# Output tail: the last residual adds, the engine that runs them, and the semaphore that releases the output stores

A Trainium2 kernel in raw Bass, reviewed for correctness before it was run.

## The reference

~~~python
import numpy as np
import jax
import jax.numpy as jnp
def _softmax(x, axis=-1):
    return jax.nn.softmax(x, axis=axis)
def _gelu(x):
    return jax.nn.gelu(x, approximate=True)
def _silu(x):
    return jax.nn.silu(x)
def _sigmoid(x):
    return jax.nn.sigmoid(x)
def _layernorm(x, axis=-1, eps=1e-05):
    m = jnp.mean(x, axis=axis, keepdims=True)
    v = jnp.var(x, axis=axis, keepdims=True)
    return (x - m) / jnp.sqrt(v + eps)
def _scatter_add(tgt, idx, src, axis=0):
    return tgt.at[idx].add(src)
def _segment_sum(src, seg, n):
    return jax.ops.segment_sum(src, seg, n)
kernel_name = 'mk_adaln_d1_jaxref_r8_d3ca7a'
def setup_inputs(seed: int=0):
    np.random.seed(seed)
    _w = jnp.asarray
    def _L0_attn_setup():
        import jax, jax.numpy as jnp
        import numpy as np
        B, T, IN_DIM, EMB = (8, 256, 128, 128)
        NEG_INF = -1e+30
        key = jax.random.key(seed)
        ks = jax.random.split(key, 7)
        s = 1.0 / np.sqrt(IN_DIM)
        return {'x': jax.random.normal(ks[0], (B, T, IN_DIM), dtype=jnp.float32), 'Wq': jax.random.normal(ks[1], (IN_DIM, EMB), dtype=jnp.float32) * s, 'bq': jax.random.normal(ks[2], (EMB,), dtype=jnp.float32) * 0.01, 'Wk': jax.random.normal(ks[3], (IN_DIM, EMB), dtype=jnp.float32) * s, 'bk': jax.random.normal(ks[4], (EMB,), dtype=jnp.float32) * 0.01, 'Wv': jax.random.normal(ks[5], (IN_DIM, EMB), dtype=jnp.float32) * s, 'bv': jax.random.normal(ks[6], (EMB,), dtype=jnp.float32) * 0.01}
    _L0_attn_in = _L0_attn_setup()
    def _L0_ffn_setup():
        import jax, jax.numpy as jnp
        import numpy as np
        B, S, H = (2, 128, 128)
        DFF = 256
        E = 8
        TOPK = 2
        def _expert_ffn(x, w1, b1, w2, b2, wg, bg, w3, b3):
            x1 = jnp.einsum('bsh,hf->bsf', x, w1) + b1
            x2 = jnp.einsum('bsh,hf->bsf', x, w2) + b2
            z = x1 * x2
            s = jax.nn.silu(jnp.einsum('bsf,fg->bsg', z, wg) + bg)
            return jnp.einsum('bsg,gh->bsh', s, w3) + b3
        key = jax.random.key(seed)
        ks = jax.random.split(key, 12)
        sc = 0.02
        return {'x': jax.random.normal(ks[0], (B, S, H), jnp.float32), 'gate_w': jax.random.normal(ks[1], (H, E), jnp.float32) * sc, 'gate_b': jnp.zeros((E,), jnp.float32), 'w1': jax.random.normal(ks[2], (E, H, DFF), jnp.float32) * sc, 'b1': jnp.zeros((E, DFF), jnp.float32), 'w2': jax.random.normal(ks[3], (E, H, DFF), jnp.float32) * sc, 'b2': jnp.zeros((E, DFF), jnp.float32), 'wg': jax.random.normal(ks[4], (E, DFF, DFF), jnp.float32) * sc, 'bg': jnp.zeros((E, DFF), jnp.float32), 'w3': jax.random.normal(ks[5], (E, DFF, H), jnp.float32) * sc, 'b3': jnp.zeros((E, H), jnp.float32)}
    _L0_ffn_in = _L0_ffn_setup()
    _L0_c = _w((lambda *s: np.random.randn(*s).astype(np.float32) * 0.05)(4, 128))
    _L0_wmod = _w((lambda *s: np.random.randn(*s).astype(np.float32) * 0.05)(128, 6 * 128) * 128 ** (-0.5))
    _d = {'L0_attn_x': _L0_attn_in['x'], 'L0_attn_Wq': _L0_attn_in['Wq'], 'L0_attn_bq': _L0_attn_in['bq'], 'L0_attn_Wk': _L0_attn_in['Wk'], 'L0_attn_bk': _L0_attn_in['bk'], 'L0_attn_Wv': _L0_attn_in['Wv'], 'L0_attn_bv': _L0_attn_in['bv'], 'L0_ffn_gate_w': _L0_ffn_in['gate_w'], 'L0_ffn_gate_b': _L0_ffn_in['gate_b'], 'L0_ffn_w1': _L0_ffn_in['w1'], 'L0_ffn_b1': _L0_ffn_in['b1'], 'L0_ffn_w2': _L0_ffn_in['w2'], 'L0_ffn_b2': _L0_ffn_in['b2'], 'L0_ffn_wg': _L0_ffn_in['wg'], 'L0_ffn_bg': _L0_ffn_in['bg'], 'L0_ffn_w3': _L0_ffn_in['w3'], 'L0_ffn_b3': _L0_ffn_in['b3'], 'L0_c': _L0_c, 'L0_wmod': _L0_wmod}
    _x0 = _d['L0_attn_x']
    _d['L0_attn_x'] = jax.random.normal(jax.random.fold_in(jax.random.key(seed), 1), (4, 512, 128), dtype=_x0.dtype)
    del _x0
    return _d
def reference(L0_attn_x, L0_attn_Wq, L0_attn_bq, L0_attn_Wk, L0_attn_bk, L0_attn_Wv, L0_attn_bv, L0_ffn_gate_w, L0_ffn_gate_b, L0_ffn_w1, L0_ffn_b1, L0_ffn_w2, L0_ffn_b2, L0_ffn_wg, L0_ffn_bg, L0_ffn_w3, L0_ffn_b3, L0_c, L0_wmod):
    def _L0_attn_ref(x, Wq, bq, Wk, bk, Wv, bv):
        import jax, jax.numpy as jnp
        import numpy as np
        B, T, IN_DIM, EMB = (8, 256, 128, 128)
        NEG_INF = -1e+30
        q = x @ Wq + bq
        k = x @ Wk + bk
        v = x @ Wv + bv
        scale = jnp.asarray(EMB, x.dtype) ** 0.5
        scores = jnp.einsum('btd,bsd->bts', q, k) / scale
        Tq = scores.shape[-2]
        causal = jnp.tril(jnp.ones((Tq, Tq), dtype=bool))
        scores = jnp.where(causal, scores, jnp.asarray(NEG_INF, scores.dtype))
        m = jnp.max(scores, axis=(-2, -1), keepdims=True)
        e = jnp.exp(scores - m)
        w = e / jnp.sum(e, axis=(-2, -1), keepdims=True)
        return jnp.einsum('bts,bsd->btd', w, v)
    def _L0_ffn_ref(x, gate_w, gate_b, w1, b1, w2, b2, wg, bg, w3, b3):
        import jax, jax.numpy as jnp
        import numpy as np
        B, S, H = (2, 128, 128)
        DFF = 256
        E = 8
        TOPK = 2
        def _expert_ffn(x, w1, b1, w2, b2, wg, bg, w3, b3):
            x1 = jnp.einsum('bsh,hf->bsf', x, w1) + b1
            x2 = jnp.einsum('bsh,hf->bsf', x, w2) + b2
            z = x1 * x2
            s = jax.nn.silu(jnp.einsum('bsf,fg->bsg', z, wg) + bg)
            return jnp.einsum('bsg,gh->bsh', s, w3) + b3
        logits = jnp.einsum('bsh,he->bse', x, gate_w) + gate_b
        topv, topi = jax.lax.top_k(logits, TOPK)
        probs = jax.nn.softmax(topv, axis=-1)
        out = jnp.zeros_like(x)
        for e in range(E):
            we = jnp.sum(probs * (topi == e), axis=-1)
            y = _expert_ffn(x, w1[e], b1[e], w2[e], b2[e], wg[e], bg[e], w3[e], b3[e])
            out = out + we[..., None] * y
        return out
    x = L0_attn_x
    mod = (_silu(L0_c) @ L0_wmod).reshape(L0_c.shape[0], 6, 1, -1)
    sa, ca, ga, sb, cb, gb = (mod[:, 0], mod[:, 1], mod[:, 2], mod[:, 3], mod[:, 4], mod[:, 5])
    ga = (2 * (ga >= 0) - 1) * jnp.maximum(jnp.abs(ga), 0.25)
    gb = (2 * (gb >= 0) - 1) * jnp.maximum(jnp.abs(gb), 0.25)
    h = _layernorm(x, axis=-1) * (1 + ca) + sa
    x = x + ga * _L0_attn_ref(h, L0_attn_Wq, L0_attn_bq, L0_attn_Wk, L0_attn_bk, L0_attn_Wv, L0_attn_bv)
    h = _layernorm(x, axis=-1) * (1 + cb) + sb
    x = x + gb * _L0_ffn_ref(h, L0_ffn_gate_w, L0_ffn_gate_b, L0_ffn_w1, L0_ffn_b1, L0_ffn_w2, L0_ffn_b2, L0_ffn_wg, L0_ffn_bg, L0_ffn_w3, L0_ffn_b3)
    return x
_drawn_inputs = setup_inputs
def setup_inputs(seed=0):
    import zlib
    import numpy as np
    out = dict(_drawn_inputs(seed))
    spreads = {'L0_ffn_gate_b': (0.0, 0.609),
     'L0_ffn_b1': (0.0, 0.8),
     'L0_ffn_b2': (0.0, 0.8),
     'L0_ffn_bg': (0.0, 0.8),
     'L0_ffn_b3': (0.0, 1.42)}
    factors = {'L0_attn_Wq': 8.0,
     'L0_attn_bq': 200.0,
     'L0_attn_Wk': 8.0,
     'L0_attn_bk': 64.0,
     'L0_attn_Wv': 8.0,
     'L0_attn_bv': 200.0,
     'L0_ffn_gate_w': 3.661,
     'L0_ffn_w1': 8.0,
     'L0_ffn_w2': 8.0,
     'L0_ffn_wg': 8.0,
     'L0_ffn_w3': 8.0,
     'L0_c': 2.991,
     'L0_wmod': 3.088}
    for name, (base, spread) in spreads.items():
        noise = np.random.default_rng([zlib.crc32(name.encode()), seed]).standard_normal(out[name].shape)
        drawn = base * np.exp(spread * noise) if base else spread * noise
        out[name] = jnp.asarray(drawn.astype(out[name].dtype))
    for name, factor in factors.items():
        out[name] = (out[name] * factor).astype(out[name].dtype)
    return out
~~~

## The kernel before

This version passed the check below.

Parts that the change does not touch are left out, as marked.

~~~python
from contextlib import ExitStack
import concourse.bass as bass
from concourse import mybir
ALU = mybir.AluOpType
ACT = mybir.ActivationFunctionType
AX_X = mybir.AxisListType.X
F32 = mybir.dt.float32
F32R = mybir.dt.float32r
BF16 = mybir.dt.bfloat16
I32 = mybir.dt.int32
U32 = mybir.dt.uint32
P = 128
RING = 3
NEG = -1e30
EPS = 1e-5
def adaln_block(nc, x_in, wq_in, bq_in, wk_in, bk_in, wv_in, bv_in, gate_w_in, gate_b_in,
                w1_in, b1_in, w2_in, b2_in, wg_in, bg_in, w3_in, b3_in, c_in, wmod_in, out):
    B, T, D = x_in.shape
    E, _, F = w1_in.shape
    assert D == P and T % P == 0 and E == 8 and F == 2 * P
    J = T // P
    NB = B * J
    FC = F // P
    K2 = 2
    NR = NB * K2
    NT = (B * T * K2) // P + E - 1
    NT += -NT % RING
    NBIAS = 3 * F + D
    SCALE = 1.0 / float(D) ** 0.5
    SCORE_AT = [0, 512, 1024, 896]
    SCORES = 1280
    assert J == 4 and T == 512
    gate_rows = nc.dram_tensor("gate_rows", (B, 2, D), F32).ap()
    h2_rows = nc.dram_tensor("h2_rows", (B * T, 2 * D), F32).ap()
    y_rows = nc.dram_tensor("y_rows", (NR * P, D), F32).ap()
# ... lines 36 to 41 left out
    with ExitStack() as ctx:
        def sb(name, shape, dt=F32):
            return ctx.enter_context(nc.sbuf_tensor(name, shape, dt))
        def sem(name):
            return ctx.enter_context(nc.semaphore(name))
        psum = ctx.enter_context(nc.psum_tensor("psum", [P, 8, 512], F32))
# ... lines 48 to 78 left out
        BIAS_AT = W3_AT + FC * D
        REC = BIAS_AT + NBIAS
# ... lines 81 to 114 left out
        topi = sb("topi", [P, NB, E], U32)
        topf = sb("topf", [P, NB, K2])
        gap = sb("gap", [P, NB])
        gap_e = sb("gap_e", [P, NB])
        den = sb("den", [P, NB])
        prob = sb("prob", [P, K2, NB])
        chosen = sb("chosen", [P, NB, K2, E])
        member = sb("member", [P, NB + 1, E], BF16)
        cnt_i = sb("cnt_i", [P, E], I32)
# ... lines 124 to 126 left out
        tiles_at = sb("tiles_at", [P, E])
        pos_c = sb("pos_c", [P, NB, K2, E])
        rank_i = sb("rank_i", [P, NR], I32)
        rank_tile = sb("rank_tile", [P, NR], I32)
        tile_at = sb("tile_at", [P, NR])
        tile_bf = sb("tile_bf", [P, NR], BF16)
        lane_i = sb("lane_i", [P, NR], I32)
        lane_f = sb("lane_f", [P, NR])
        lane_hot = sb("lane_hot", [P, NR, P], BF16)
        tile_hot = ex[:, 0:NR * NT // 2].bitcast(BF16).rearrange("p (n t) -> p n t", t=NT)
        row_val = norms[:, :, :, :, :].rearrange("p a b j d -> p (a b j d)")[:, 0:NR * NT].bitcast(BF16) \
            .rearrange("p (n a t) -> p n a t", a=2, t=NT)
        te_cmp = att[0:1].rearrange("p j d -> p (j d)")[:, 0:NT * E].rearrange("p (t e) -> p t e", e=E)
        te_f = sb("te_f", [1, NT])
        te = sb("te", [1, NT], I32)
        row_lo = sb("row_lo", [P, NT])
        row_i = sb("row_i", [P, NT], I32)
        tok_a = sb("tok_a", [P, NT], I32)
        tok_b = sb("tok_b", [P, NT], I32)
        tok_i = sb("tok_i", [P, NT], I32)
        xg = sb("xg", [P, RING, 2 * P])
        xt = sb("xt", [P, 2 * P], F32R)
        x12 = h2t
        gs = att[:].rearrange("p j d -> p (j d)")[:, 0:F]
        z = sb("z", [P, F])
        zt_hi = sb("zt_hi", [P, F], F32R)
        zt_lo = sb("zt_lo", [P, F], F32R)
        s = sb("s", [P, F])
        st = sb("st", [P, F])
# ... lines 156 to 213 left out
        h2_ready = sem("h2_ready")
        h2_stored = [sem(f"h2_stored{n}") for n in range(2)]
        x2t_ps_ready = sem("x2t_ps_ready")
        h2t_ready = sem("h2t_ready")
# ... lines 218 to 223 left out
        lane_ready = sem("lane_ready")
        tile_hot_ready = sem("tile_hot_ready")
        row_p_ready = sem("row_p_ready")
        pool_hot_ready = sem("pool_hot_ready")
# ... lines 228 to 230 left out
        rows_idx_ready = sem("rows_idx_ready")
        gathered = [sem(f"gathered{r}") for r in range(RING)]
        scattered = [sem(f"scattered{r}") for r in range(RING)]
        m_xt_ps = sem("m_xt_ps")
        m_xt = sem("m_xt")
        m_up_ps = sem("m_up_ps")
        m_x12 = sem("m_x12")
        m_z = sem("m_z")
        m_zt_ps = sem("m_zt_ps")
        m_zt_hi = sem("m_zt_hi")
        m_zt_lo = sem("m_zt_lo")
        m_g_ps = sem("m_g_ps")
        m_gs = sem("m_gs")
        m_s = sem("m_s")
        m_st_ps = sem("m_st_ps")
        m_st = sem("m_st")
        m_y_ps = sem("m_y_ps")
        m_y = sem("m_y")
        y_loaded = [sem(f"y_loaded{b}") for b in range(B)]
        weighted = sem("weighted")
        mixed = sem("mixed")
        gated = sem("gated")
        last_gated = sem("last_gated")
        out_ready = sem("out_ready")
        pool_out_ready = sem("pool_out_ready")
        out_stored = sem("out_stored")
        rec_all = rec[:, :, :].rearrange("p e n -> p (e n)")
        h2t_v = h2t[:].rearrange("p (j d) -> p j d", j=J)
        w3 = rec[:, :, W3_AT:BIAS_AT].bitcast(F32)
        ysb = raw[:, :].rearrange("p (n d) -> p n d", d=D)
        PASS = 2 * RING
        FIRST = RING + 1
        LANES_POOL = 13
        NCH = 4
        CH = E // NCH
        def att_of(b):
            return (att[:], h2t_v)[b % 2]
        def turned2_in(b):
            return 7 if b < B - 1 else 3
        def weights(n):
            es = slice(n % NCH * CH, n % NCH * CH + CH)
            full = raw[:, :].rearrange("p (e n) -> p e n", e=E)[:, es]
            hi, lo = (W12_HI, W12_LO) if n < NCH else (WG_HI, WG_LO)
            return full, rec[:, es, hi:hi + 2 * F], rec[:, es, lo:lo + 2 * F]
        block = ctx.enter_context(nc.Block())
        @block.sync
        def _(sp):
            sp.dma_start(c_sb[:], c_in).then_inc(c_loaded, 16)
            sp.dma_start(x[:, 0], x_v[:, 0]).then_inc(x_loaded[0], 16)
            sp.dma_start(wmod[:], wmod_in).then_inc(wmod_loaded, 16)
            for b in range(1, B):
                sp.dma_start(x[:, b], x_v[:, b]).then_inc(x_loaded[b], 16)
            for n, w in enumerate((wq_in, wk_in)):
                sp.dma_start(wqk[:, n], w).then_inc(wqkv_loaded, 16)
            sp.dma_start(wv[:], wv_in).then_inc(wqkv_loaded, 16)
            with nc.allow_non_contiguous_dma("one value to each partition"):
                for n, w in enumerate((bq_in, bk_in)):
                    sp.dma_start(bqk[:, n:n + 1], col(w)).then_inc(small_loaded, 16)
            sp.dma_start(bv_bc[:], row(bv_in).to_broadcast([P, D])).then_inc(small_loaded, 16)
            sp.dma_start(gate_w[:], gate_w_in).then_inc(small_loaded, 16)
            sp.dma_start(gate_b[:], row(gate_b_in).to_broadcast([P, E])).then_inc(small_loaded, 16)
            sp.wait_ge(gates_ready, 1)
            sp.dma_start(gate_rows, gates[:]).then_inc(gates_stored, 16)
            raw12 = raw[:, :].rearrange("p (e t f) -> p e t f", e=E, t=2)
            sp.dma_start(raw12[:, :, 0], w1_in.rearrange("e h f -> h e f")).then_inc(w12_loaded, 16)
            sp.dma_start(raw12[:, :, 1], w2_in.rearrange("e h f -> h e f")).then_inc(w12_loaded, 16)
            sp.wait_ge(gates_stored, 16)
            for n, g in enumerate((ga, gb)):
                sp.dma_start(g[:], gate_rows[:, n].unsqueeze(0).to_broadcast([P, B, D])).then_inc(gates_loaded, 16)
            at = BIAS_AT
            for b_in in (b1_in, b2_in, bg_in, b3_in):
                n = b_in.shape[1]
                sp.dma_start(rec[:, :, at:at + n].bitcast(F32), b_in.unsqueeze(0).to_broadcast([P, E, n])) \
                    .then_inc(bias_loaded, 16)
                at += n
            w3_v = w3_in.rearrange("e (c p) d -> p c e d", c=FC)
            for n in range(FC):
                sp.dma_start(w3[:, :, n * D:n * D + D], w3_v[:, n]).then_inc(w3_loaded, 16)
            sp.wait_ge(w_hi_ready, NCH)
            sp.wait_ge(w_lo_ready, NCH)
            rawg = raw[:, :].rearrange("p (e c g) -> p e c g", c=FC, e=E)
            wg_v = wg_in.rearrange("e (c p) g -> p c e g", c=FC)
            for n in range(FC):
                sp.dma_start(rawg[:, :, n], wg_v[:, n]).then_inc(wg_loaded, 16)
            for b in range(B):
                sp.wait_ge(h2_ready, b + 1)
                sp.dma_start(h2_v[:, b], h2[:].rearrange("p j a d -> p j (a d)").bitcast(F32)).then_inc(h2_stored[b % 2], 16)
            for r in range(RING):
                sp.wait_ge(scattered[r], 16 * (NT // RING))
            for b in range(B):
                n = J * K2
                sp.dma_start(ysb[:, b * n:b * n + n], y_v[:, b * n:b * n + n]).then_inc(y_loaded[b], 16)
            for b in range(B):
                if b == B - 2:
                    sp.wait_ge(pool_out_ready, 1)
                else:
                    sp.wait_ge(out_ready, b + 1 if b < B - 2 else b)
                sp.dma_start(out_v[:, b], x[:, b]).then_inc(out_stored, 16)
            sp.wait_ge(out_stored, 16 * B)
        @block.gpsimd
        def _(pool):
            steps = [0]
            def done(ins):
                steps[0] += 1
                ins.then_inc(const_step, 1)
                pool.wait_ge(const_step, steps[0])
            nc.gpsimd.memset(eps_col[:], EPS)
            nc.gpsimd.memset(ones[:], 1.0)
            done(nc.gpsimd.memset(ident[:], 0.0))
            done(nc.gpsimd.affine_select(out=ident[:], in_=ident[:], compare_op=ALU.not_equal, fill=1.0, base=0,
                                         pattern=[[-1, P]], channel_multiplier=1))
            nc.gpsimd.memset(ones_bf[:], 1.0)
            done(nc.gpsimd.memset(causal[:], 0.0))
            done(nc.gpsimd.tensor_copy(ident_bf[:], ident[:]))
            nc.gpsimd.affine_select(out=causal[:], in_=causal[:], compare_op=ALU.is_ge, fill=NEG, base=0,
                                    pattern=[[1, P]], channel_multiplier=-1)
            nc.gpsimd.affine_select(out=before[:], in_=ones_bf[:], compare_op=ALU.is_gt, fill=0.0, base=0,
                                    pattern=[[1, P]], channel_multiplier=-1).then_inc(consts_ready, 1)
            nc.gpsimd.iota(iota_i[:], pattern=[[1, P]], base=0, channel_multiplier=0)
            nc.gpsimd.iota(part_i[:], pattern=[[0, 1]], base=0, channel_multiplier=1)
            done(nc.gpsimd.iota(kb_i[:], pattern=[[1, NR]], base=1, channel_multiplier=0))
            nc.gpsimd.tensor_copy(iota_f[:], iota_i[:])
            nc.gpsimd.tensor_copy(iota_bf[:], iota_i[:])
            nc.gpsimd.tensor_copy(part_f[:], part_i[:])
            nc.gpsimd.tensor_scalar(kb_bf[:], kb_i[:], float(P), None, ALU.mult).then_inc(iota_ready, 1)
            def weights_lo(n):
                pool.wait_ge(w12_loaded if n < NCH else wg_loaded, 32)
                pool.wait_ge(w_hi_ready, n + 1)
                full, hi, lo = weights(n)
                nc.gpsimd.tensor_tensor(lo, full, hi.bitcast(F32), ALU.subtract).then_inc(w_lo_ready, 1)
            counts = [0]
            def refine1(first, last, ready):
# ... lines 363 to 365 left out
                def then(ins):
                    counts[0] += 1
                    ins.then_inc(norm1_step, 1)
                    pool.wait_ge(norm1_step, counts[0])
                pool.wait_ge(var1_ready, ready)
                pool.wait_ge(rs1_ready, ready)
                then(nc.gpsimd.tensor_scalar(even, mv1[:, :, 1], EPS, None, ALU.add))
                then(nc.gpsimd.tensor_tensor(odd, even, guess, ALU.mult))
                then(nc.gpsimd.tensor_tensor(even, odd, guess, ALU.mult))
                then(nc.gpsimd.tensor_scalar(odd, even, -0.5, 1.5, ALU.mult, ALU.add))
                then(nc.gpsimd.tensor_tensor(rstd[:, 0, rows], odd, guess, ALU.mult))
                then(nc.gpsimd.tensor_tensor(even, mv1[:, :, 0], rstd[:, 0, rows], ALU.mult))
                then(nc.gpsimd.tensor_scalar(nmr[:, 0, rows], even, -1.0, None, ALU.mult))
            def normalise1(b):
                if b >= 2:
                    pool.wait_ge(xt_ps_ready, b - 1)
                for j in range(J):
                    n = b * J + j
                    ins = nc.gpsimd.tensor_scalar(xn[:, b % 2, j], x[:, b, j], rstd[:, 0, n:n + 1], nmr[:, 0, n:n + 1],
                                             ALU.mult, ALU.add)
                ins.then_inc(xn_ready, 1)
            refine1(1, 2, 2)
# ... lines 388 to 393 left out
            def gather(t):
                if t >= RING:
                    pool.wait_ge(m_xt_ps, t - RING + 1)
                nc.gpsimd.indirect_dma_start(
                    xg[:, t % RING], None, h2_rows,
                    bass.IndirectOffsetOnAxis(tok_i[:, t:t + 1].bitcast(U32), axis=0)).then_inc(gathered[t % RING], 16)
            def scatter(t):
                pool.wait_ge(m_y, t + 1)
                nc.gpsimd.indirect_dma_start(
                    y_rows, bass.IndirectOffsetOnAxis(row_i[:, t:t + 1].bitcast(U32), axis=0),
                    y[:, t % RING], None, bounds_check=NR * P - 1, oob_is_err=False).then_inc(scattered[t % RING], 16)
            pool.wait_ge(lane_ready, 1)
            for n in range(LANES_POOL):
                ins = nc.gpsimd.tensor_scalar(lane_hot[:, n], iota_bf[:], lane_f[:, n:n + 1], None, ALU.is_equal)
            ins.then_inc(pool_hot_ready, 1)
            pool.wait_ge(rows_idx_ready, 1)
            for n in range(2):
                pool.wait_ge(h2_stored[n], 16 * (B // 2))
            ahead = RING + 3
            for t in range(ahead):
                gather(t)
            for t in range(NT):
                if t + ahead < NT:
                    gather(t + ahead)
                scatter(t)
            for b in range(B - 1):
                pool.wait_ge(mixed, b + 1)
                nc.gpsimd.tensor_tensor(att_of(b), att_of(b), gb[:, b].unsqueeze(1).to_broadcast([P, J, P]),
                                        ALU.mult).then_inc(gated, 1)
            pool.wait_ge(gated, B - 1)
            nc.gpsimd.tensor_tensor(x[:, B - 2], att_of(B - 2), x[:, B - 2], ALU.add).then_inc(pool_out_ready, 1)
        class Expert:
            def __init__(self, engine):
                self.engine = engine
                self.regs = [engine.alloc_register(f"rec_of_tile{r}") for r in range(PASS)]
                self.held = {}
            def load(self, n, t):
                n %= PASS
                self.engine.reg_load(self.regs[n], te[0:1, bass.ds(t, 1)])
                self.held[n] = self.engine.snap(self.regs[n], min_val=0, max_val=(E - 1) * REC)
            def hold(self, n):
                for back in range(4):
                    r = (n - back) % PASS
                    self.held[r] = self.engine.snap(self.regs[r], min_val=0, max_val=(E - 1) * REC)
            def cut(self, n, at, size):
                return rec_all[:, bass.ds(self.held[n % PASS] + at, size)]
        def pipeline(engine, step):
            last = NT // RING - 1
            at = lambda turn, slot: (turn % 2) * RING + slot
            every = (True, True, True, True, True)
            step(-1, at(-1, 1), True, True, False, False, False)
            step(-1, at(-1, 2), True, True, True, False, False)
            step(0, at(0, 0), True, True, True, True, False)
            step(0, at(0, 1), *every)
            step(0, at(0, 2), *every)
# ... lines 449 to 462 left out
        def _(act):
# ... lines 464 to 475 left out
            def ht_take(b):
                act.wait_ge(xt_ps_ready, b + 1)
                if b == 0:
                    act.wait_ge(mod_ready, 1)
                else:
                    act.wait_ge(v_ps_ready, b)
                for h in (ht_hi, ht):
# ... lines 483 to 495 left out
            def weights_hi(n):
                act.wait_ge(w12_loaded if n < NCH else wg_loaded, 32)
                full, hi, _ = weights(n)
                ac(hi, full, ACT.Copy).then_inc(w_hi_ready, 1)
# ... lines 500 to 515 left out
            def h2_take(b):
                act.wait_ge(h2_ps_ready, b + 1)
                if b >= 1:
                    act.wait_ge(h2_stored[(b - 1) % 2], 16 * ((b - 1) // 2 + 1))
                ac(h2[:, :, 0], psum[:, 0].rearrange("p (j d) -> p j d", j=J), ACT.Copy).then_inc(h2_hi_ready, 1)
            def guess1(first, last, ready):
                act.wait_ge(var1_ready, ready)
# ... lines 523 to 530 left out
            for b in range(B + 2):
# ... lines 532 to 546 left out
                if 2 <= b < B or b == B + 1:
                    h2_take(b - 2 if b < B else B - 2)
            act.wait_ge(gap_ready, 1)
            ac(gap_e[:], gap[:], ACT.Exp).then_inc(gap_e_ready, 1)
            nc.scalar.preload_act_table_set("silu_and_others")
            h2_take(B - 1)
            act.wait_ge(tile_hot_ready, 1)
            ac(row_val[:, :, 0], tile_hot, ACT.Copy, scale=part_f[:, 0:1]).then_inc(row_p_ready, 1)
            def xt_round(count):
                act.wait_ge(m_xt_ps, count)
                ac(xt[:], psum[:, 0, 0:2 * P], ACT.Copy).then_inc(m_xt, 1)
            def step(turn, n, up, nxt, mid, back, down, fresh=False):
# ... lines 559 to 564 left out
                if up:
                    act.wait_ge(m_zt_ps, i + 1)
                    ac(zt_hi[:], psum[:, 2, 0:F], ACT.Copy).then_inc(m_zt_hi, 1)
                if mid:
                    act.wait_ge(m_gs, i)
# ... lines 570 to 579 left out
        def _(dve):
# ... lines 581 to 609 left out
            def ht_rest(b):
                dve.wait_ge(ht_ready, b + 1)
                vec.tensor_tensor(ht_lo[:], ht[:], ht_hi[:].bitcast(F32), ALU.subtract).then_inc(ht_lo_ready, 1)
            def qk_rest(b):
                for n in range(2):
                    dve.wait_ge(qk_hi_ready, 2 * b + n + 1)
                    vec.scalar_tensor_tensor(out=qk_lo[:, n], in0=psum[:, 1 + n], scalar=bqk[:, n:n + 1],
                                             in1=qk_hi[:, n].bitcast(F32), op0=ALU.add, op1=ALU.subtract) \
                        .then_inc(qk_lo_ready, 1)
            def v_take(b):
# ... lines 620 to 622 left out
                vec.tensor_tensor(v[:, b % 2], psum[:, 3].rearrange("p (j d) -> p j d", j=J),
                                  bv_bc[:].unsqueeze(1).to_broadcast([P, J, P]), ALU.add).then_inc(v_ready, 1)
            def h2_rest(b):
                dve.wait_ge(h2_hi_ready, b + 1)
                vec.tensor_tensor(h2[:, :, 1], psum[:, 0].rearrange("p (j d) -> p j d", j=J),
                                  h2[:, :, 0].bitcast(F32), ALU.subtract).then_inc(h2_ready, 1)
            def logits_take(b):
                dve.wait_ge(logits_ps_ready, b + 1)
                blocks = slice(b * J, b * J + J)
                vec.tensor_tensor(logits[:, blocks], psum[:, 7, 0:J * E].rearrange("p (j e) -> p j e", e=E),
                                  gate_b[:].unsqueeze(1).to_broadcast([P, J, E]), ALU.add).then_inc(logits_ready, 1)
                dve.wait_ge(logits_ready, b + 1)
                for n in range(b * J, b * J + J):
# ... lines 636 to 647 left out
            for j in range(J):
                ins = vec.tensor_scalar(xn[:, 0, j], x[:, 0, j], rstd[:, 0, j:j + 1], nmr[:, 0, j:j + 1],
                                        ALU.mult, ALU.add)
            ins.then_inc(xn_ready, 1)
            dve.wait_ge(mod_ps, 1)
# ... lines 653 to 660 left out
            dve.wait_ge(wqk_hi_ready, 1)
            vec.tensor_tensor(wqk_lo[:], wqk[:], wqk_hi[:].bitcast(F32), ALU.subtract).then_inc(wqk_ready, 1)
            ht_rest(0)
            dve.wait_ge(gates_ps, 1)
            g_ps = psum[0:B, 4, 0:2 * D].rearrange("p (n d) -> p n d", n=2)
            done(vec.tensor_scalar(gate_sign[:], g_ps, 0.0, 2.0, ALU.is_ge, ALU.mult))
            done(vec.scalar_tensor_tensor(out=gates[:], in0=gate_sign[:], scalar=-1.0, in1=g_ps,
                                          op0=ALU.add, op1=ALU.mult))
            done(vec.tensor_scalar(gates[:], gates[:], 0.25, None, ALU.max))
            vec.scalar_tensor_tensor(out=gates[:], in0=gate_sign[:], scalar=-1.0, in1=gates[:],
                                     op0=ALU.add, op1=ALU.mult).then_inc(gates_ready, 1)
            vec.memset(member[:, NB], 0.0)
            dve.wait_ge(small_loaded, 80)
# ... lines 674 to 678 left out
            for b in range(B + 2):
# ... lines 680 to 693 left out
                if b == B:
                    dve.wait_ge(norm2_ready, B)
                    dve.wait_ge(x2t_ps_ready, B - 2)
                    for n in range(NB - J, NB):
                        ins = vec.tensor_scalar(xn2[:, (B - 1) % 2, n % J], x[:, B - 1, n % J], rstd[:, 1, n:n + 1],
                                                nmr[:, 1, n:n + 1], ALU.mult, ALU.add)
                    ins.then_inc(xn2_ready, 1)
                if b < B:
                    dve.wait_ge(gmx_bc_ready, b + 1)
                    vec.tensor_scalar(nbias[:], psum[:, 6, tiny:tiny + 1], -SCALE, None, ALU.mult) \
                        .then_inc(nbias_ready, 1)
                if b + 1 < B:
# ... lines 706 to 717 left out
                if b < B:
# ... lines 719 to 722 left out
                    vec.scalar_tensor_tensor(out=att[:], in0=psum[:, 7].rearrange("p (j d) -> p j d", j=J),
                                             scalar=rinv[:, 0:1], in1=over_j(ga, b), op0=ALU.mult, op1=ALU.mult) \
                        .then_inc(att_ready, 1)
                    dve.wait_ge(att_ready, b + 1)
                    vec.tensor_tensor(x[:, b], att[:], x[:, b], ALU.add).then_inc(x1_ready, 1)
                    dve.wait_ge(x1_ready, b + 1)
                    variances(1, range(b * J, b * J + J), var2_ready)
            done(vec.tensor_copy(topf[:], topi[:, :, 0:K2]))
            dve.wait_ge(iota_ready, 1)
            done(vec.tensor_tensor(chosen[:], iota_f[:, 0:E].unsqueeze(1).unsqueeze(1).to_broadcast([P, NB, K2, E]),
                                   topf[:].unsqueeze(3).to_broadcast([P, NB, K2, E]), ALU.is_equal))
            vec.tensor_tensor(member[:, 0:NB], chosen[:, :, 0], chosen[:, :, 1], ALU.add).then_inc(member_ready, 1)
            vec.tensor_tensor(gap[:], topv[:, :, 1], topv[:, :, 0], ALU.subtract).then_inc(gap_ready, 1)
            h2_rest(B - 2)
            dve.wait_ge(ranks_ready, 1)
            ranks = psum[:, 7, 0:(NB + 1) * E].rearrange("p (n e) -> p n e", e=E)
            done(vec.tensor_tensor(pos_c[:], chosen[:], ranks[:, 0:NB].unsqueeze(2).to_broadcast([P, NB, K2, E]),
                                   ALU.mult))
            with nc.allow_low_precision("a count is a whole number below 2 ** 24"):
                done(vec.tensor_reduce(rank_i[:].rearrange("p (n k) -> p n k", k=K2), pos_c[:], AX_X, ALU.add))
            done(vec.tensor_scalar(lane_i[:], rank_i[:], P - 1, None, ALU.bitwise_and))
            vec.tensor_copy(lane_f[:], lane_i[:]).then_inc(lane_ready, 1)
            done(vec.tensor_scalar(cnt_i[:], ranks[:, NB], float(P - 1), None, ALU.add))
            done(vec.tensor_scalar(tiles_i[:], cnt_i[:], 7, None, ALU.arith_shift_right))
            done(vec.tensor_copy(tiles_f[:], tiles_i[:]))
            done(vec.tensor_tensor_scan(tiles_to[:], ones[:, 0:E], tiles_f[:], 0.0, ALU.mult, ALU.add))
            done(vec.tensor_tensor(tiles_at[:], tiles_to[:], tiles_f[:], ALU.subtract))
            vec.tensor_scalar(rank_tile[:], rank_i[:], 7, None, ALU.arith_shift_right)
            done(vec.tensor_tensor(pos_c[:], chosen[:], tiles_at[:].unsqueeze(1).unsqueeze(1)
                                   .to_broadcast([P, NB, K2, E]), ALU.mult))
            done(vec.tensor_reduce(tile_at[:].rearrange("p (n k) -> p n k", k=K2), pos_c[:], AX_X, ALU.add))
            done(vec.tensor_tensor(tile_bf[:], tile_at[:], rank_tile[:], ALU.add))
            h2_rest(B - 1)
            vec.tensor_tensor(tile_hot, iota_bf[:, 0:NT].unsqueeze(1).to_broadcast([P, NR, NT]),
                              tile_bf[:].unsqueeze(2).to_broadcast([P, NR, NT]), ALU.is_equal).then_inc(tile_hot_ready, 1)
            dve.wait_ge(tile_hot_ready, 1)
            vec.tensor_tensor(row_val[:, :, 1], tile_hot, kb_bf[:].unsqueeze(2).to_broadcast([P, NR, NT]), ALU.mult)
            dve.wait_ge(lane_ready, 1)
            for n in range(LANES_POOL, NR):
                vec.tensor_scalar(lane_hot[:, n], iota_bf[:], lane_f[:, n:n + 1], None, ALU.is_equal) \
                    .then_inc(hot_ready, 1)
            done(vec.tensor_tensor(te_cmp, iota_f[0:1, 0:NT].unsqueeze(2).to_broadcast([1, NT, E]),
                                   tiles_to[0:1].unsqueeze(1).to_broadcast([1, NT, E]), ALU.is_ge))
            done(vec.tensor_reduce(te_f[:], te_cmp, AX_X, ALU.add))
            vec.tensor_scalar(te[:], te_f[:], float(E - 1), float(REC), ALU.min, ALU.mult).then_inc(te_ready, 1)
            dve.wait_ge(rows_ps_ready, 1)
            done(vec.tensor_copy(row_lo[:], psum[:, 6, 0:NT]))
            done(vec.scalar_tensor_tensor(out=row_i[:], in0=psum[:, 6, NT:2 * NT], scalar=-float(P), in1=row_lo[:],
                                          op0=ALU.add, op1=ALU.add))
            vec.tensor_scalar(tok_a[:], row_i[:], 8, 7, ALU.arith_shift_right, ALU.arith_shift_left)
            done(vec.tensor_scalar(tok_b[:], row_i[:], P - 1, None, ALU.bitwise_and))
            vec.scalar_tensor_tensor(out=tok_i[:], in0=tok_a[:], scalar=0.0, in1=tok_b[:], op0=ALU.max, op1=ALU.add) \
                .then_inc(rows_idx_ready, 1)
            dve.wait_ge(gap_e_ready, 1)
            done(vec.tensor_scalar(den[:], gap_e[:], 1.0, None, ALU.add))
            done(vec.reciprocal(prob[:, 0], den[:]))
            done(vec.tensor_tensor(prob[:, 1], gap_e[:], prob[:, 0], ALU.mult))
            def step(turn, n, up, nxt, mid, back, down, fresh=False):
                slot = n % RING
                i = turn * RING + (slot + 2)
                if fresh:
                    expert.hold(n)
                if down:
                    b3 = expert.cut(n - 3, BIAS_AT + 3 * F, D).bitcast(F32)
                if up:
                    b12 = expert.cut(n, BIAS_AT, 2 * F).bitcast(F32)
                    dve.wait_ge(m_up_ps, i + 1)
                    vec.tensor_tensor(x12[:], psum[:, 1], b12, ALU.add).then_inc(m_x12, 1)
                if nxt:
                    expert.load(n + 1, i + 1)
                if up:
                    dve.wait_ge(m_x12, i + 1)
                    vec.tensor_tensor(z[:], x12[:, 0:F], x12[:, F:2 * F], ALU.mult).then_inc(m_z, 1)
                if down:
                    dve.wait_ge(m_y_ps, i - 2)
                    earlier = turn if slot else turn - 1
                    if not (isinstance(earlier, int) and earlier <= 0):
                        dve.wait_ge(scattered[(slot + 2) % RING], earlier * 16)
                    vec.tensor_tensor(y[:, (slot + 2) % RING], psum[:, 5, 0:P], b3, ALU.add).then_inc(m_y, 1)
                if mid:
                    bg = expert.cut(n - 1, BIAS_AT + 2 * F, F).bitcast(F32)
                    dve.wait_ge(m_g_ps, i)
                    vec.tensor_tensor(gs, psum[:, 3, 0:F], bg, ALU.add).then_inc(m_gs, 1)
                if up:
                    dve.wait_ge(m_zt_hi, i + 1)
                    vec.tensor_tensor(zt_lo[:], psum[:, 2, 0:F], zt_hi[:].bitcast(F32), ALU.subtract).then_inc(m_zt_lo, 1)
            expert = Expert(dve)
            dve.wait_ge(te_ready, 1)
            dve.wait_ge(bias_loaded, 64)
            expert.load(FIRST, 0)
            pipeline(dve, step)
            for b in range(B):
                dve.wait_ge(weighted, b + 1)
                if b >= 2:
                    dve.wait_ge(out_ready, b - 1)
                for j in range(J):
                    n = b * J + j
                    ins = vec.scalar_tensor_tensor(out=att_of(b)[:, j], in0=ysb[:, K2 * n + 1], scalar=prob[:, 1, n:n + 1],
                                                   in1=ysb[:, K2 * n], op0=ALU.mult, op1=ALU.add)
                if b == B - 1:
                    done(ins)
                    vec.tensor_tensor(att_of(b), att_of(b), over_j(gb, b), ALU.mult).then_inc(last_gated, 1)
                else:
                    ins.then_inc(mixed, 1)
                if 1 <= b < B - 1:
                    dve.wait_ge(gated, b)
                    vec.tensor_tensor(x[:, b - 1], att_of(b - 1), x[:, b - 1], ALU.add).then_inc(out_ready, 1)
            dve.wait_ge(last_gated, 1)
            vec.tensor_tensor(x[:, B - 1], att_of(B - 1), x[:, B - 1], ALU.add).then_inc(out_ready, 1)
        @block.tensor
        def _(pe):
            mm = nc.tensor.matmul
            def split_product(acc, w_hi, w_lo, m_hi, m_lo, masked=False):
                mm(acc, w_hi, m_hi, start=True, stop=False)
                if masked:
                    mm(acc[:, 0:P], ident_bf[:], causal[:], start=False, stop=False, skip_group_check=True)
                mm(acc, w_hi, m_lo, start=False, stop=False)
                return mm(acc, w_lo, m_hi, start=False, stop=True)
            pe.wait_ge(silu_c_done, 1)
            pe.wait_ge(consts_ready, 1)
            nc.tensor.transpose(psum[:, 7, 0:B], cs[:], ident[0:B, 0:B]).then_inc(c_t_ps, 1)
            pe.wait_ge(c_t_ready, 1)
            pe.wait_ge(wmod_loaded, 16)
            for n, part in enumerate((0, 1, 3, 4)):
                ins = mm(psum[:, 3, n * B:n * B + B], wmod[:, part * D:part * D + D], c_t[:], start=True, stop=True)
            ins.then_inc(mod_ps, 1)
            def turn_x(b):
                pe.wait_ge(xn_ready, b + 1)
                for j in range(J):
                    ins = nc.tensor.transpose(psum[:, 0, j * P:j * P + P], xn[:, b % 2, j], ident[:])
                ins.then_inc(xt_ps_ready, 1)
            def project_qk(b, n):
                if n == 0:
                    pe.wait_ge(ht_lo_ready, b + 1)
                    if b == 0:
                        pe.wait_ge(wqk_ready, 1)
                    else:
                        pe.wait_ge(qk_lo_ready, 2 * b)
                split_product(psum[:, 1 + n], wqk_hi[:, n], wqk_lo[:, n], ht_hi[:], ht_lo[:]).then_inc(qk_ps_ready, 1)
            def project_v(b):
                if b == 0:
                    pe.wait_ge(mod_ready, 1)
                else:
                    pe.wait_ge(v_ready, b)
                for j in range(J):
                    ins = mm(psum[:, 3, j * P:j * P + P], ht[:, j * P:j * P + P], wv[:], start=True, stop=True)
                ins.then_inc(v_ps_ready, 1)
            def scores(b):
                pe.wait_ge(qk_lo_ready, 2 * b + 2)
                if b == 0:
                    pe.wait_ge(gates_ready, 1)
                else:
                    pe.wait_ge(exp_done, b)
                    pe.wait_ge(rinv_ready, b)
# ... lines 877 to 903 left out
            def turn_x2(b):
                pe.wait_ge(xn2_ready, b + 1)
                if b < B - 1:
                    pe.wait_ge(att_ready, b + 2)
                    if b >= 1:
                        pe.wait_ge(logits_ready, b)
                else:
                    pe.wait_ge(v_ready, B)
                for j in range(J):
# ... lines 913 to 987 left out
            def step(turn, n, up, nxt, mid, back, down, fresh=False):
# ... lines 989 to 1013 left out
                if mid:
                    pe.wait_ge(m_zt_lo, i)
                    acc = psum[:, 3, 0:F]
                    for c in range(FC):
# ... lines 1018 to 1035 left out
_INS = ['L0_attn_x', 'L0_attn_Wq', 'L0_attn_bq', 'L0_attn_Wk', 'L0_attn_bk', 'L0_attn_Wv', 'L0_attn_bv',
        'L0_ffn_gate_w', 'L0_ffn_gate_b', 'L0_ffn_w1', 'L0_ffn_b1', 'L0_ffn_w2', 'L0_ffn_b2', 'L0_ffn_wg',
        'L0_ffn_bg', 'L0_ffn_w3', 'L0_ffn_b3', 'L0_c', 'L0_wmod']
_OUTS = [((4, 512, 128), 'float32')]
def kernel(**inputs):
# ... lines 1041 to 1046 left out
    for name in _INS:
        a = _np.ascontiguousarray(inputs[name])
        arrays[f"in_{name}_dram"] = a
        args.append(nc.dram_tensor(f"in_{name}_dram", a.shape, _mybir.dt.from_np(a.dtype), kind="ExternalInput").ap())
    for i, (shape, dtype) in enumerate(_OUTS):
        dt = _mybir.dt.from_np(_np.dtype(dtype))
        args.append(nc.dram_tensor(f"out_{i}_dram", shape, dt, kind="ExternalOutput").ap())
# ... lines 1054 to 1058 left out
~~~

## The change

The tail combines each batch's two expert rows, scales them by the gate `gb`, adds them to the residual `x` and stores the result. This version puts all four residual adds on the Vector engine, so Pool only applies the gate for batches 0 to 2. One semaphore, `out_ready`, then counts finished batches, and the store loop waits for `b + 1` without special cases. A few long statements are also re-wrapped.

~~~diff
--- before.py
+++ after.py
@@ -251,9 +251,8 @@
         mixed = sem("mixed")
         gated = sem("gated")
         last_gated = sem("last_gated")
         out_ready = sem("out_ready")
-        pool_out_ready = sem("pool_out_ready")
         out_stored = sem("out_stored")
         rec_all = rec[:, :, :].rearrange("p e n -> p (e n)")
         h2t_v = h2t[:].rearrange("p (j d) -> p j d", j=J)
         w3 = rec[:, :, W3_AT:BIAS_AT].bitcast(F32)
@@ -313,19 +312,17 @@
             for n in range(FC):
                 sp.dma_start(rawg[:, :, n], wg_v[:, n]).then_inc(wg_loaded, 16)
             for b in range(B):
                 sp.wait_ge(h2_ready, b + 1)
-                sp.dma_start(h2_v[:, b], h2[:].rearrange("p j a d -> p j (a d)").bitcast(F32)).then_inc(h2_stored[b % 2], 16)
+                sp.dma_start(h2_v[:, b], h2[:].rearrange("p j a d -> p j (a d)").bitcast(F32)) \
+                    .then_inc(h2_stored[b % 2], 16)
             for r in range(RING):
                 sp.wait_ge(scattered[r], 16 * (NT // RING))
             for b in range(B):
                 n = J * K2
                 sp.dma_start(ysb[:, b * n:b * n + n], y_v[:, b * n:b * n + n]).then_inc(y_loaded[b], 16)
             for b in range(B):
-                if b == B - 2:
-                    sp.wait_ge(pool_out_ready, 1)
-                else:
-                    sp.wait_ge(out_ready, b + 1 if b < B - 2 else b)
+                sp.wait_ge(out_ready, b + 1)
                 sp.dma_start(out_v[:, b], x[:, b]).then_inc(out_stored, 16)
             sp.wait_ge(out_stored, 16 * B)
         @block.gpsimd
         def _(pool):
@@ -419,10 +416,8 @@
             for b in range(B - 1):
                 pool.wait_ge(mixed, b + 1)
                 nc.gpsimd.tensor_tensor(att_of(b), att_of(b), gb[:, b].unsqueeze(1).to_broadcast([P, J, P]),
                                         ALU.mult).then_inc(gated, 1)
-            pool.wait_ge(gated, B - 1)
-            nc.gpsimd.tensor_tensor(x[:, B - 2], att_of(B - 2), x[:, B - 2], ALU.add).then_inc(pool_out_ready, 1)
         class Expert:
             def __init__(self, engine):
                 self.engine = engine
                 self.regs = [engine.alloc_register(f"rec_of_tile{r}") for r in range(PASS)]
@@ -753,9 +748,10 @@
             done(vec.tensor_reduce(tile_at[:].rearrange("p (n k) -> p n k", k=K2), pos_c[:], AX_X, ALU.add))
             done(vec.tensor_tensor(tile_bf[:], tile_at[:], rank_tile[:], ALU.add))
             h2_rest(B - 1)
             vec.tensor_tensor(tile_hot, iota_bf[:, 0:NT].unsqueeze(1).to_broadcast([P, NR, NT]),
-                              tile_bf[:].unsqueeze(2).to_broadcast([P, NR, NT]), ALU.is_equal).then_inc(tile_hot_ready, 1)
+                              tile_bf[:].unsqueeze(2).to_broadcast([P, NR, NT]), ALU.is_equal) \
+                .then_inc(tile_hot_ready, 1)
             dve.wait_ge(tile_hot_ready, 1)
             vec.tensor_tensor(row_val[:, :, 1], tile_hot, kb_bf[:].unsqueeze(2).to_broadcast([P, NR, NT]), ALU.mult)
             dve.wait_ge(lane_ready, 1)
             for n in range(LANES_POOL, NR):
@@ -804,9 +800,10 @@
                     dve.wait_ge(m_g_ps, i)
                     vec.tensor_tensor(gs, psum[:, 3, 0:F], bg, ALU.add).then_inc(m_gs, 1)
                 if up:
                     dve.wait_ge(m_zt_hi, i + 1)
-                    vec.tensor_tensor(zt_lo[:], psum[:, 2, 0:F], zt_hi[:].bitcast(F32), ALU.subtract).then_inc(m_zt_lo, 1)
+                    vec.tensor_tensor(zt_lo[:], psum[:, 2, 0:F], zt_hi[:].bitcast(F32), ALU.subtract) \
+                        .then_inc(m_zt_lo, 1)
             expert = Expert(dve)
             dve.wait_ge(te_ready, 1)
             dve.wait_ge(bias_loaded, 64)
             expert.load(FIRST, 0)
@@ -816,16 +813,17 @@
                 if b >= 2:
                     dve.wait_ge(out_ready, b - 1)
                 for j in range(J):
                     n = b * J + j
-                    ins = vec.scalar_tensor_tensor(out=att_of(b)[:, j], in0=ysb[:, K2 * n + 1], scalar=prob[:, 1, n:n + 1],
-                                                   in1=ysb[:, K2 * n], op0=ALU.mult, op1=ALU.add)
+                    ins = vec.scalar_tensor_tensor(out=att_of(b)[:, j], in0=ysb[:, K2 * n + 1],
+                                                   scalar=prob[:, 1, n:n + 1], in1=ysb[:, K2 * n],
+                                                   op0=ALU.mult, op1=ALU.add)
                 if b == B - 1:
                     done(ins)
                     vec.tensor_tensor(att_of(b), att_of(b), over_j(gb, b), ALU.mult).then_inc(last_gated, 1)
                 else:
                     ins.then_inc(mixed, 1)
-                if 1 <= b < B - 1:
+                if b >= 1:
                     dve.wait_ge(gated, b)
                     vec.tensor_tensor(x[:, b - 1], att_of(b - 1), x[:, b - 1], ALU.add).then_inc(out_ready, 1)
             dve.wait_ge(last_gated, 1)
             vec.tensor_tensor(x[:, B - 1], att_of(B - 1), x[:, B - 1], ALU.add).then_inc(out_ready, 1)
~~~

## The check

The check is the build for the chip, then a run in the instruction-level simulator with its race detector on. The run must end, and the outputs must be finite and agree with the reference within bounds. The ways it can end:

A. it passes
B. a data race: two accesses to the same memory (SBUF, PSUM or DRAM) that nothing orders, a PSUM bank conflict among them
C. a semaphore race: a wait that different increments can meet, or an increment or clear that is not ordered with a wait and can change what the wait sees
D. deadlock or hang: instructions wait on each other for ever, whether the build finds the cycle, the simulator stops, or the run times out
E. NaN or inf turns up in an output or on the way
F. wrong values: finite, but they differ from the reference by more than the check allows
G. a read of memory that was never written or still holds another tile's data, or an access out of bounds
H. the build refuses the kernel: no space, an operand or instruction that the hardware rules do not allow, or a check of the builder such as low-precision accumulation
I. the chip stops the program with an error

## The review, before the run

With `B = 4`, `att_of(b)` is `att` for b = 0 and 2, and `h2t_v` for b = 1 and 3. The only behavioural change is in the tail. The other hunks re-wrap calls with the same arguments.

**DVE, trip by trip.**
- b=0: the mix writes `att` and `mixed` becomes 1.
- b=1: the mix writes `h2t` and `mixed` becomes 2. DVE waits `gated` 1, then `x[0] += att` makes `out_ready` 1.
- b=2: DVE waits `out_ready` 1 and the mix writes `att`, so `mixed` becomes 3. It waits `gated` 2, then `x[1] += h2t` makes `out_ready` 2.
- b=3: DVE waits `out_ready` 2 and the mix writes `h2t`. After `done(ins)`, the gate multiply sets `last_gated`. The widened `if b >= 1` waits `gated` 3, then `x[2] += att` makes `out_ready` 3.
- After the loop: DVE waits `last_gated` 1, then `x[3] += h2t` makes `out_ready` 4.

**Counts.** There are four increments of `out_ready`. SP waits `out_ready, b + 1`, which is 1, 2, 3, 4, and increment k is the add into `x[:, k-1]`. Each store therefore follows its own add. Under the old numbering the last batch was increment 3. The store loop was renumbered along with the extra increment, so no early store remains.

**Deadlock.** The new DVE wait is `gated >= 3`. Pool's third multiply needs `mixed` 3, which DVE issued at b=2. Pool waits for nothing from b=3, so no cycle exists. Pool's old wait on `gated` is gone together with the Pool add that depended on it, and nothing that remains depends on it.

**Reuse of `att`.** At b=2 the mix overwrites `att` after `out_ready` 1. That implies the `x[0]` add has read it, and this add itself followed Pool's gate 0. Batch 2's content is gated in place by Pool and read by DVE only after `gated` 3. Nothing writes `att` afterwards.

**Reuse of `h2t`.** At b=3 the mix follows `out_ready` 2, so the `x[1]` add is over. While Pool gates `att` for batch 2, DVE works in `h2t`, which is a different tensor. The batch 3 multiply has `done(ins)` in front of it and the final add has `dve.wait_ge(last_gated, 1)`. Both same-engine read-after-writes therefore have the semaphore that the Trainium skill's page "VectorE: DVE Perf Modes" calls for.

**`x[:, 2]`.** Its writer moves from Pool to DVE. DVE itself wrote the earlier value and waited `x1_ready`. The normalisation that reads it feeds the transposes, h2 and the logits, which DVE consumed long before. The slices `x[:, 2]` and `x[:, 3]` are disjoint, so the two final adds need no order between them.

**Semaphore order.** Increments 3 and 4 of `out_ready` have no wait on `out_ready` between them. Both come from DVE, whose queue the skill's PSUM page calls strict FIFO. The loop that increments `hot_ready` on consecutive DVE instructions already has this pattern in the version that passed. `gated` still has one incrementing engine, and its third increment now has a DVE waiter.

**Removed semaphore.** The declaration, the increment and the wait of `pool_out_ready` are all gone. A leftover use in unshown code would be a build error, but all three known uses are in the diff.

**Operands and numerics.** The new DVE add has the same shapes, fp32 dtype and partition start as the neighbouring `x[:, b - 1]` adds. No PSUM is touched. It is the same fp32 sum on another engine.

**Least trusted place.** The b=3 trip deserves the least trust, because the added `x[2]` step sits between the `last_gated` multiply and its wait. That step touches neither `h2t` nor `x[:, 3]`, so the place holds.

Chances: A 95%, B 1.5%, C 1%, D 0.5%, E 0.2%, F 0.8%, G 0.3%, H 0.5%, I 0.2%.

Forecast: A

## The result

The version passed the check.

## Which parts matter

Each of these was run through the same check:

- the change without its part at lines 317 to 317 (from `sp.dma_start(h2_v[:, b], h2[:].rearrange("p j a d -> p j (a d)").bitca`) of the kernel before: passed the check
- the change without its part at lines 808 to 808 (from `vec.tensor_tensor(zt_lo[:], psum[:, 2, 0:F], zt_hi[:].bitcast(F32), AL`) of the kernel before: passed the check

## Why

The only functional change is in the tail: the `x[:, B - 2]` add moves from Pool to DVE, and `out_ready` becomes the only semaphore that releases the output stores. The version passed with the race detector on.

**Store against add.** DVE increments `out_ready` four times: at trips b = 1, 2 and 3 under `if b >= 1`, and once after the loop. Increment k follows the add into `x[:, k-1]`. SP's `sp.wait_ge(out_ready, b + 1)` waits for 1, 2, 3 and 4, so each store follows its own add.
- Slip (not run): keep the old `b + 1 if b < B - 2 else b` for the last batch. SP would wait for 3, which is now the add into `x[:, 2]`, and the store of `x[:, 3]` could overlap its own add.
- Slip (not run): leave `if 1 <= b < B - 1` as it was. Only three increments would come, SP would wait for a fourth for ever, and batch 2 would never get its add.

**Pool's gate against DVE's add.** For batch 2, Pool multiplies `att` in place and increments `gated` to 3. DVE's `dve.wait_ge(gated, b)` at b = 3 stands directly before the add that reads `att`. Without that wait (not run), DVE could read `att` while Pool still wrote it.

**No cycle.** In DVE's code, the increment that brings `mixed` to 3 is on trip b = 2, and the wait for `gated` 3 is on trip b = 3. Pool's third multiply waits for `mixed` 3 and for nothing from trip b = 3, so it can finish and release DVE.

**Reuse of the two buffers.** Batches 0 and 2 share `att`; batches 1 and 3 share `h2t`. The mix of batch 2 runs after `dve.wait_ge(out_ready, b - 1)` with value 1, so the `x[:, 0]` add has read `att`. The mix of batch 3 runs after value 2, so the `x[:, 1]` add has read `h2t`. The add moved to trip b = 3 reads `att`, which nothing in the tail rewrites after Pool's third multiply.

**Same-engine dependence of the last batch.** On trip b = 3 the mix goes through `done(ins)`, the multiply increments `last_gated`, and the final add follows `dve.wait_ge(last_gated, 1)`. The moved add now sits between the multiply and that wait. It touches `att` and `x[:, 2]`, while the multiply writes `h2t`, so it disturbs neither side.

**Numbers.** The operands, shapes and fp32 type of the add are unchanged. Only the engine differs.

**What the runs settle.** The full version passes. The two runs with one part left out each undo a re-wrapped statement, the store into `h2_v` and the `zt_lo` subtract. Both passed, as expected of changes in layout only. No run isolates a part of the tail, so the need for each tail edit is argued from the code. The lines that raise `weighted` and those that normalise batch 2 into `xn2` are not printed. That they are ordered with the moved add rests on the pass rather than on lines that can be quoted.

## On a chip

The pass gives no timing for moving the add from Pool to DVE, and nothing shown measures it. The same-engine dependences of the last batch do not lean on the DVE pipeline flush, which the Trainium skill's VectorE page says does not make a read-after-write safe: the code has `done(ins)` and the `last_gated` wait there. No run on a chip is shown.

## The review in hindsight

The forecast was right. The deciding step was the trip-by-trip count of `out_ready`, set against SP's waits: "Each store therefore follows its own add." It then noted that the store loop "was renumbered along with the extra increment", which closes a fault that such a change invites, a store one increment early.

The deadlock check was sound too: it placed the increment of `mixed` to 3 on trip b=2, ahead of the new wait for `gated` 3. The review also singled out the b=3 trip and cleared it by naming the buffers on each side.

One step is thinner than the rest. For `x[:, 2]` it says the normalised value feeds work "which DVE consumed long before" and quotes no wait. `h2_rest(B - 2)`, with its `dve.wait_ge(h2_hi_ready, b + 1)`, is a printed DVE step that could anchor the claim, though part of the chain behind it is not printed. The conclusion stood.

## What to carry to other kernels

When a producing step moves to another engine and its private semaphore is folded into a shared counter, check first that its increments have a fixed order, as those on one engine's own instructions do here and those of several engines or of DMAs need not. Then list every increment of that counter in that order and match each waiter's number to the increment it needs. Recheck waits whose text is old but whose meaning shifts because a new increment now comes earlier. Then check that the engine taking over the step waits for the producer of its operand, and that this producer does not depend on anything later in the taking engine's own code.
